# A change to a kernel

A Trainium2 kernel in Tile for eight cores. Each change is traced through the code before it is run; then its result is given, and at the end why.

## The inputs

From the reference program:

~~~python
kernel_name = 'mk_conv_seq_d2_conv_nchw512_0b164e'
~~~

The reference program's inputs, by name, type and shape, before any split over the cores:

~~~text
x: bfloat16 [8, 512, 32, 32]
L0_conv_gn_gamma: bfloat16 [512]
L0_conv_gn_beta: bfloat16 [512]
L0_conv_wq: bfloat16 [512, 512]
L0_conv_bq: bfloat16 [512]
L0_conv_wk: bfloat16 [512, 512]
L0_conv_bk: bfloat16 [512]
L0_conv_wv: bfloat16 [512, 512]
L0_conv_bv: bfloat16 [512]
L0_conv_wo: bfloat16 [512, 512]
L0_conv_bo: bfloat16 [512]
L0_conv_ln_gamma: bfloat16 [512]
L0_conv_ln_beta: bfloat16 [512]
L1_conv_gn_scale: bfloat16 [512]
L1_conv_gn_bias: bfloat16 [512]
L1_conv_qkv_w: bfloat16 [1536, 512]
L1_conv_qkv_b: bfloat16 [1536]
L1_conv_proj_w: bfloat16 [512, 512]
L1_conv_proj_b: bfloat16 [512]
~~~

## The kernel

This version passes the check below. Parts that the changes do not touch are left out, as marked.

~~~python
import math
from collections import deque
import concourse.bass as bass
from concourse import mybir
from concourse.kernels.custom_comms.operand import get_peer_info
from concourse.libnrt import PhysicalAddress, logical_to_physical_core_id
from concourse.masks import make_identity
BF = mybir.dt.bfloat16
F32 = mybir.dt.float32
ALU = mybir.AluOpType
AF = mybir.ActivationFunctionType
ENG = mybir.EngineType
P = 128
C = 512
T = 1024
NT = C // P
RMIN, RMAX = math.exp(-64.0), math.exp(40.0)
GROUPS = [list(range(8))]
def _rsqrt(nc, small, dst, src):
    lnv = small.tile([P, dst.shape[1]], F32, name="lnv", bufs=4)
    nc.scalar.activation(out=lnv[:], in_=src, func=AF.Ln)
    nc.scalar.activation(out=dst, in_=lnv[:], func=AF.Exp, scale=-0.5)
def _mean_e2(nc, small, me, stats, ct, nchunk):
    mv = small.tile([P, 2], F32, name="mv", bufs=4)
    nc.vector.bn_aggr(out=mv[:], in_=stats[:, ct, 0:nchunk, :])
# ... lines 26 to 51 stand in the diff
    nc = tc.nc
    out = outs[0]
# ... lines 54 to 65 stand in the diff
        with tc.If(flag > 0):
            _careful(tc, nc, ins, out, *shared)
def _careful(tc, nc, ins, out, wT, cvec, cvec4, ident, gmat, e0, bo_row):
    xin = ins["x"].rearrange("b (ct p) h w -> b p ct (h w)", p=P)
    ov = out.rearrange("b (m p) h w -> b p m (h w)", p=P)
    with (
        tc.sbuf_pool(name="cwork", bufs=1) as work,
        tc.sbuf_pool(name="csmall", bufs=2) as small,
        tc.psum_pool(name="cs", bufs=2) as spool,
# ... lines 75 to 84 stand in the diff
        kt = work.tile([P, NT, T], BF, name="ckt")
        v = work.tile([P, 8, C], BF, name="cv")
        ctxT = work.tile([P, NT, T], BF, name="cctxT")
        o = work.tile([P, NT, T], BF, name="co")
        def layer(src, w, gamma, beta, biasq, biask, biasv, scale):
            stats = small.tile([P, NT, 2, 6], F32, name="cstats")
            me = small.tile([P, 2, NT], F32, name="cme")
            for ct in range(NT):
# ... lines 93 to 99 stand in the diff
                    for h in range(2):
                        for ct in range(NT):
                            nc.tensor.matmul(ps[:, h * 512:(h + 1) * 512], wT[name + w][:, ct, p * P:(p + 1) * P],
                                             xn[:, ct, h * 512:(h + 1) * 512], start=ct == 0, stop=ct == NT - 1)
                    nc.scalar.activation(out=dst[:, p, :], in_=ps[:], func=AF.Identity, bias=bias(p))
            for k in range(8):
                ps = mpool.tile([P, C], F32, name="m")
                for ct in range(NT):
                    nc.tensor.matmul(ps[:], xn[:, ct, k * P:(k + 1) * P], wT["v" + w][:, ct, :], start=ct == 0, stop=ct == NT - 1)
                nc.vector.tensor_copy(out=v[:, k, :], in_=ps[:])
            for t in range(8):
                pc = apool.tile([P, 8, 64], F32, name="cA")
                den = small.tile([P, 8, 1], F32, name="cden")
                for hd in range(8):
                    p, r = hd // 2, slice(hd % 2 * 64, hd % 2 * 64 + 64)
                    ps = spool.tile([P, T], F32, name="cS")
                    for h in range(2):
                        nc.tensor.matmul(ps[:, h * 512:(h + 1) * 512], qt[r, p, t * P:(t + 1) * P], kt[r, p, h * 512:(h + 1) * 512],
                                         start=True, stop=True, tile_position=(hd % 2 * 64, 0))
                    mx = small.tile([P, 1], F32, name="cmx")
                    nc.vector.tensor_reduce(out=mx[:], in_=ps[:], axis=mybir.AxisListType.X, op=ALU.max)
                    nm = small.tile([P, 1], F32, name="cnm")
                    nc.vector.tensor_scalar(out=nm[:], in0=mx[:], scalar1=-scale, scalar2=None, op0=ALU.mult)
                    pr = small.tile([P, T], BF, name="cP")
                    nc.scalar.activation(out=pr[:], in_=ps[:], func=AF.Exp, scale=scale, bias=nm[:], accum_out=den[:, hd, :])
                    pt = tpool.tile([P, 8, P], BF, name="cT")
# ... lines 126 to 134 left out
                ctx = small.tile([P, 8, 64], BF, name="cctx")
                nc.vector.tensor_tensor(out=ctx[:], in0=pc[:], in1=rd[:].broadcast_to([P, 8, 64]), op=ALU.mult)
                pt = mpool.tile([P, NT, P], BF, name="m")
# ... lines 138 to 143 left out
        for ct in range(NT):
            nc.vector.tensor_scalar(out=xb[:, ct, :], in0=xb[:, ct, :], scalar1=cvec("L0_conv_ln_beta", ct), scalar2=None, op0=ALU.add)
        for t in range(8):
            ps = mpool.tile([P, C], F32, name="m")
            for ct in range(NT):
                nc.tensor.matmul(ps[:], ctxT[:, ct, t * P:(t + 1) * P], wT["o0"][:, ct, :], start=ct == 0, stop=False)
            nc.tensor.matmul(ps[:], e0[:], bo_row[:], start=False, stop=True)
            y = small.tile([P, C], BF, name="cy")
            st = small.tile([P, 6], F32, name="cst")
            nc.vector.bn_stats(out=st[:], in_=ps[:])
            mv = small.tile([P, 2], F32, name="cmv")
            nc.vector.bn_aggr(out=mv[:], in_=st[:])
            ve = small.tile([P, 1], F32, name="cve")
            nc.vector.tensor_scalar(out=ve[:], in0=mv[:, 1:2], scalar1=1e-5, scalar2=None, op0=ALU.add)
            rs = small.tile([P, 1], F32, name="crs")
            _rsqrt(nc, small, rs[:], ve[:])
            nc.vector.tensor_scalar(out=y[:], in0=ps[:], scalar1=mv[:, 0:1], scalar2=rs[:], op0=ALU.subtract, op1=ALU.mult)
            pt = mpool.tile([P, NT, P], BF, name="m")
            for ct in range(NT):
                nc.tensor.transpose(pt[:, ct, :], y[:, ct * P:(ct + 1) * P], ident[:])
            for ct in range(NT):
                nc.vector.scalar_tensor_tensor(out=x1[:, ct, t * P:(t + 1) * P], in0=pt[:, ct, :], scalar=cvec("L0_conv_ln_gamma", ct),
                                               in1=xb[:, ct, t * P:(t + 1) * P], op0=ALU.mult, op1=ALU.add)
        layer(x1, "1", cvec4("L1_conv_gn_scale"), cvec4("L1_conv_gn_bias"), lambda p: cvec("L1_conv_qkv_b", p),
              lambda p: cvec("L1_conv_qkv_b", 4 + p), lambda p: cvec("L1_conv_qkv_b", 8 + p), 0.125)
        for m in range(NT):
            for h in range(2):
                ps = mpool.tile([P, C], F32, name="m")
                for ct in range(NT):
                    nc.tensor.matmul(ps[:], wT["o1"][:, ct, m * P:(m + 1) * P], ctxT[:, ct, h * 512:(h + 1) * 512],
# ... lines 174 to 191 stand in the diff
    nc.gpsimd.memset(gmat[:], 1.0 / 16.0)
    nc.gpsimd.affine_select(out=gmat[:], in_=gmat[:], compare_op=ALU.is_ge, fill=0.0, base=0,
# ... lines 194 to 204 stand in the diff
        col[name] = r0
        r0 += n
# ... lines 207 to 505 stand in the diff
    def tokens(t, t0, t1):
        return t[:, 0:NT * (t1 - t0)].rearrange("p (m t) -> p m t", m=NT)
    every = {t0: work.tile([P, 7, width(t0, t1)], BF, name=f"every{t0}") for t0, t1 in ranges}
# ... lines 509 to 519 stand in the diff
        nc.vector.scalar_tensor_tensor(out=o[:, n - 2:n], in0=lo[:].broadcast_to([P, 2]), scalar=RMIN, in1=ok[:].broadcast_to([P, 2]),
                                       op0=ALU.is_ge, op1=ALU.mult)
    def all_flags(o):
        n = o.shape[1]
        ok7 = small.tile([P, 1], F32, name="ok7")
# ... lines 525 to 535 stand in the diff
    with tc.collective(replica_groups=GROUPS, shared_outs=[every[t0][:] for t0, _ in ranges], sems=len(ranges)) as cc:
        def gather(o, t0, t1):
            i = ranges.index((t0, t1))
            for arm in tc.SwitchCoreId([ENG.Pool], n=256):
                rank = arm.logical % 8
                if rank == 0:
                    if i == 0:
                        cc.wait_entry_barrier(synchronizes=[every[a][:] for a, _ in ranges])
                    inc = sum(get_peer_info(chip_peer(arm, r), arm.pa).peer_dma_mask.bit_count() for r in range(1, 8))
                    cc.wait_inc(cc.sems[i], inc, acquire=[every[t0][:]])
                else:
                    to = get_peer_info(arm.pa, chip_peer(arm, 0))
                    cc.remote_dma(every[t0][:, rank - 1, :], o[:], remote_sem=cc.sems[i], pid=to.peer_pid,
                                  routing_id=to.peer_routing_id, dma_engine_mask=to.peer_dma_mask)
# ... lines 550 to 568 stand in the diff
                                     skip_group_check=True)
                for m in range(NT):
                    nc.vector.scalar_tensor_tensor(out=tokens(o, t0, t1)[:, m, :], in0=ps[:, m, :], scalar=cvec("L1_conv_proj_b", m),
                                                   in1=x1[:, m, t0:t1], op0=ALU.add, op1=ALU.add)
                own_flag(o)
                gather(o, t0, t1)
# ... lines 575 to 579 stand in the diff
~~~

## The check

Each version is built for the chip and then run in the instruction-level simulator with its race detector on. The run must end, and the outputs must be finite and agree with the reference within bounds. A version can fail by a data race, a semaphore race, a deadlock, NaN or inf, wrong values, a read of memory that it has not written, or a refusal by the build. The simulator fills memory that was never written with NaN and refuses most reads of bytes that still belong to an earlier tile. Tile gives a tile its slot at its first write; tiles of one tag take their slots in the order in which the code first writes them, while other ready work may be reordered; a deadlock over slots is found when the kernel is built. The race detector takes semaphore waits and drains, with what follows from them, as order. Queue order serves between TensorE's matmuls and transposes, except in the row-tile case below; on another engine it does not order a compute instruction's write after an earlier compute instruction's read, whatever the distance. It also counts as data races, when nothing orders them, two engines on one PSUM bank and 32-partition quadrant, reads included; two matmuls from different row tiles of one tiling mode into one bank and quadrant; and two Pool instructions in which different Q7 cores both read or both write the same 16 partitions, the cores being counted from each operand's start partition. A wait on an engine's compute instruction covers its earlier compute instructions. Most reads of SBUF or PSUM bytes last written under another tensor's name are refused, padding included.

## Change 1, to the kernel above

~~~diff
--- before.py
+++ after.py
@@ -26,26 +26,22 @@
     nc.vector.tensor_copy(out=me[:, 0, ct:ct + 1], in_=mv[:, 0:1])
     nc.vector.scalar_tensor_tensor(out=me[:, 1, ct:ct + 1], in0=mv[:, 0:1], scalar=mv[:, 0:1], in1=mv[:, 1:2],
                                    op0=ALU.mult, op1=ALU.add)
-def _group_norm(nc, small, mpool, gmat, src, dst, me, gamma, beta):
-    pg = mpool.tile([P, 2, NT], F32, name="m")
-    nc.tensor.matmul(pg[:], gmat[:].rearrange("p a b -> p (a b)"), me[:], start=True, stop=True)
-    gm = small.tile([P, 2, NT], F32, name="gm")
-    nc.vector.tensor_copy(out=gm[:], in_=pg[:])
+def _gn_coef(nc, small, pg, gamma, beta):
+    mu = small.tile([P, NT], F32, name="mu")
+    nc.vector.tensor_copy(out=mu[:], in_=pg[:, 0, :])
     m2 = small.tile([P, NT], F32, name="m2")
-    nc.vector.tensor_tensor(out=m2[:], in0=gm[:, 0, :], in1=gm[:, 0, :], op=ALU.mult)
+    nc.vector.tensor_tensor(out=m2[:], in0=pg[:, 0, :], in1=mu[:], op=ALU.mult)
     ve = small.tile([P, NT], F32, name="ve")
-    nc.vector.scalar_tensor_tensor(out=ve[:], in0=gm[:, 1, :], scalar=1e-5, in1=m2[:], op0=ALU.add, op1=ALU.subtract)
+    nc.vector.scalar_tensor_tensor(out=ve[:], in0=pg[:, 1, :], scalar=1e-5, in1=m2[:], op0=ALU.add, op1=ALU.subtract)
     rs = small.tile([P, NT], F32, name="rs")
     _rsqrt(nc, small, rs[:], ve[:])
     a = small.tile([P, NT], F32, name="ga")
     nc.vector.tensor_tensor(out=a[:], in0=rs[:], in1=gamma, op=ALU.mult)
     t = small.tile([P, NT], F32, name="gt")
-    nc.vector.tensor_tensor(out=t[:], in0=gm[:, 0, :], in1=a[:], op=ALU.mult)
+    nc.vector.tensor_tensor(out=t[:], in0=mu[:], in1=a[:], op=ALU.mult)
     b = small.tile([P, NT], F32, name="gb")
     nc.vector.tensor_tensor(out=b[:], in0=beta, in1=t[:], op=ALU.subtract)
-    for ct in range(NT):
-        nc.vector.tensor_scalar(out=dst[:, ct, :], in0=src[:, ct, :], scalar1=a[:, ct:ct + 1], scalar2=b[:, ct:ct + 1],
-                                op0=ALU.mult, op1=ALU.add)
+    return a, b
 def input_shard_spec():
     return {}
 def kernel(tc, ins, outs):
@@ -54,12 +50,12 @@
     with tc.sbuf_pool(name="const", bufs=1) as const:
         with (
             tc.sbuf_pool(name="work", bufs=1) as work,
-            tc.sbuf_pool(name="pp", bufs=6) as pp,
+            tc.sbuf_pool(name="pp", bufs=9) as pp,
             tc.sbuf_pool(name="small", bufs=3) as small,
             tc.psum_pool(name="spool", bufs=3) as spool,
             tc.psum_pool(name="apool", bufs=1) as apool,
             tc.psum_pool(name="mpool", bufs=1) as mpool,
-            tc.manual_schedule(engines={ENG.PE, ENG.Activation}),
+            tc.manual_schedule(engines={ENG.PE, ENG.Activation, ENG.Pool}),
         ):
             unsafe, shared = _emit(tc, nc, ins, out, const, work, pp, small, spool, apool, mpool)
         flag = nc.values_load(unsafe[0:1, 0:1], min_val=0, max_val=1)
@@ -75,10 +71,10 @@
         tc.psum_pool(name="ct", bufs=1) as tpool,
         tc.psum_pool(name="ca", bufs=1) as apool,
         tc.psum_pool(name="cm", bufs=1) as mpool,
-        tc.For_i(0, 8) as b,
+        tc.For_i(0, 8) as bi,
     ):
         xb = work.tile([P, NT, T], BF, name="cxb")
-        nc.sync.dma_start(out=xb[:], in_=xin[bass.ds(b, 1)].rearrange("b p ct t -> (b p) ct t"))
+        nc.sync.dma_start(out=xb[:], in_=xin[bass.ds(bi, 1)].rearrange("b p ct t -> (b p) ct t"))
         x1 = work.tile([P, NT, T], BF, name="cx1")
         xn = work.tile([P, NT, T], BF, name="cxn")
         qt = work.tile([P, NT, T], BF, name="cqt")
@@ -93,7 +89,12 @@
                 for j in range(2):
                     nc.vector.bn_stats(out=stats[:, ct, j, :], in_=src[:, ct, j * 512:(j + 1) * 512])
                 _mean_e2(nc, small, me, stats, ct, 2)
-            _group_norm(nc, small, mpool, gmat, src, xn, me, gamma, beta)
+            pg = mpool.tile([P, 2, NT], F32, name="m")
+            nc.tensor.matmul(pg[:], gmat[:].rearrange("p a b -> p (a b)"), me[:], start=True, stop=True)
+            a, b = _gn_coef(nc, small, pg, gamma, beta)
+            for ct in range(NT):
+                nc.vector.tensor_scalar(out=xn[:, ct, :], in0=src[:, ct, :], scalar1=a[:, ct:ct + 1], scalar2=b[:, ct:ct + 1],
+                                        op0=ALU.mult, op1=ALU.add)
             for dst, name, bias in ((qt, "q", biasq), (kt, "k", biask)):
                 for p in range(NT):
                     ps = spool.tile([P, T], F32, name="cS")
@@ -174,18 +175,67 @@
                                      start=ct == 0, stop=ct == NT - 1)
                 nc.vector.scalar_tensor_tensor(out=o[:, m, h * 512:(h + 1) * 512], in0=ps[:], scalar=cvec("L1_conv_proj_b", m),
                                                in1=x1[:, m, h * 512:(h + 1) * 512], op0=ALU.add, op1=ALU.add)
-        nc.sync.dma_start(out=ov[bass.ds(b, 1)].rearrange("b p m t -> (b p) m t"), in_=o[:])
+        nc.sync.dma_start(out=ov[bass.ds(bi, 1)].rearrange("b p m t -> (b p) m t"), in_=o[:])
+class Work:
+    def __init__(self):
+        self.items = []
+        self.done = {}
+        self.g = 0
+    def push(self, keys, fn, cost, deps=()):
+        self.items.append((keys, fn, cost, [d if isinstance(d, tuple) and isinstance(d[1], int) and isinstance(d[0], tuple) else (d, 1) for d in deps]))
+    def run(self, item):
+        self.items.remove(item)
+        for key, _ in item[3]:
+            self.need(key)
+        item[1]()
+        for key in item[0]:
+            self.done[key] = self.g
+    def need(self, key):
+        while key not in self.done:
+            item = next((i for i in self.items if key in i[0]), None)
+            assert item is not None, key
+            self.run(item)
+    def fill(self, most):
+        for item in self.items:
+            if item[2] <= most and all(k in self.done and self.done[k] + d <= self.g for k, d in item[3]):
+                self.run(item)
+                return item[2]
+        return 0.0
+    def drain(self):
+        while self.items:
+            self.run(self.items[0])
+JOBS = [(p, t0, 256) for p in range(4) for t0 in (0, 256)]
+JOBS += [(p, 512, 256) for p in range(4)]
+JOBS += [(p, t0, 128) for t0 in (768, 896) for p in range(4)]
+LAST = 896
+def _job_start(t):
+    return t // 2 * 256 if t < 6 else t * P
 def _emit(tc, nc, ins, out, const, work, pp, small, spool, apool, mpool):
     xb = work.tile([P, NT, T], BF, name="xb")
     pid = nc.sync.partition_id()
     xin = ins["x"].rearrange("b (ct p) h w -> b ct p (h w)", p=P)
     for ct in range(NT):
         nc.sync.dma_start(out=xb[:, ct, :], in_=xin[bass.ds(pid, 1), ct].rearrange("b p t -> (b p) t"))
+    wsrc = [
+        ("q0", ins["L0_conv_wq"], 0), ("k0", ins["L0_conv_wk"], 0), ("v0", ins["L0_conv_wv"], 0), ("o0", ins["L0_conv_wo"], 0),
+        ("q1", ins["L1_conv_qkv_w"], 0), ("k1", ins["L1_conv_qkv_w"], C), ("v1", ins["L1_conv_qkv_w"], 2 * C),
+        ("o1", ins["L1_conv_proj_w"], 0),
+    ]
+    wT = {}
+    for name, src, r0 in wsrc:
+        wT[name] = const.tile([P, NT, C], BF, name="wT_" + name)
+        for ct in range(NT):
+            nc.sync.dma_start_transpose(out=wT[name][:, ct, :], in_=src[r0:r0 + C, ct * P:(ct + 1) * P])
     rows = [
         ("L0_conv_gn_gamma", 4), ("L0_conv_gn_beta", 4), ("L0_conv_bq", 4), ("L0_conv_bk", 4),
         ("L0_conv_bv", 4), ("L0_conv_ln_gamma", 4), ("L0_conv_ln_beta", 4),
         ("L1_conv_gn_scale", 4), ("L1_conv_gn_bias", 4), ("L1_conv_qkv_b", 12), ("L1_conv_proj_b", 4),
     ]
+    nrow = sum(n for _, n in rows)
+    vrows = [const.tile([16, P], BF, name="vrow0"), const.tile([nrow - 16, P], BF, name="vrow1")]
+    col = {}
+    r0 = 0
+    nc.scalar.preload_act_table_set("natural_log_exp_and_others")
     ident = const.tile([P, P], BF, name="ident")
     make_identity(nc, ident[:])
     gmat = const.tile([P, 8, 16], F32, name="gmat")
@@ -194,11 +244,6 @@
                             pattern=[[-16, 8], [0, 16]], channel_multiplier=1)
     nc.gpsimd.affine_select(out=gmat[:], in_=gmat[:], compare_op=ALU.is_ge, fill=0.0, base=15,
                             pattern=[[16, 8], [0, 16]], channel_multiplier=-1)
-    nc.scalar.preload_act_table_set("natural_log_exp_and_others")
-    nrow = sum(n for _, n in rows)
-    vrows = [const.tile([16, P], BF, name="vrow0"), const.tile([nrow - 16, P], BF, name="vrow1")]
-    col = {}
-    r0 = 0
     for i, (name, n) in enumerate(rows):
         eng, part, off = (nc.scalar, vrows[0], 0) if i < 4 else (nc.gpsimd, vrows[1], 16)
         eng.dma_start(out=part[r0 - off:r0 - off + n, :], in_=ins[name].rearrange("(n p) -> n p", p=P))
@@ -207,299 +252,286 @@
     bo_row = const.tile([P, C], BF, name="bo_row")
     nc.vector.memset(bo_row[:], 0.0)
     nc.gpsimd.dma_start(out=bo_row[0:1, :], in_=ins["L0_conv_bo"].rearrange("(a n) -> a n", a=1))
-    wsrc = [
-        ("q0", ins["L0_conv_wq"][:, :]), ("k0", ins["L0_conv_wk"][:, :]),
-        ("v0", ins["L0_conv_wv"][:, :]), ("o0", ins["L0_conv_wo"][:, :]),
-        ("q1", ins["L1_conv_qkv_w"][0:C, :]), ("k1", ins["L1_conv_qkv_w"][C:2 * C, :]),
-        ("v1", ins["L1_conv_qkv_w"][2 * C:3 * C, :]), ("o1", ins["L1_conv_proj_w"][:, :]),
-    ]
-    wn, wT = {}, {}
-    for name, src in wsrc:
-        wn[name] = work.tile([P, NT, C], BF, name="wn", bufs=4)
-        nc.sync.dma_start(out=wn[name][:], in_=src.rearrange("(ot p) c -> p ot c", p=P))
-        wT[name] = const.tile([P, NT, C], BF, name="wT_" + name)
     e0 = const.tile([P, P], BF, name="e0")
     nc.vector.memset(e0[:], 0.0)
     nc.vector.memset(e0[0:1, :], 1.0)
+    gsum = const.tile([P, 8, 16], F32, name="gsum")
+    nc.vector.tensor_scalar(out=gsum[:], in0=gmat[:], scalar1=1.0 / T, scalar2=None, op0=ALU.mult)
     cols = const.tile([P, nrow], F32, name="cols")
+    bo_all = const.tile([P, C], F32, name="bo_all")
     def cvec(name, i):
         return cols[:, col[name] + i:col[name] + i + 1]
     def cvec4(name, off=0):
         return cols[:, col[name] + off:col[name] + off + 4]
-    def ps_big(dt=F32):
-        return spool.tile([P, 2, 512] if dt == F32 else [P, 4, 512], dt, name="S")
+    def ps_big():
+        return spool.tile([P, 2, 512], F32, name="S")
     def ps_misc(shape, dt=F32):
         return mpool.tile(shape, dt, name="m")
-    def transpose_weight(name, evac):
-        ps = ps_big(BF)
-        for ct in range(NT):
-            for ot in range(NT):
-                nc.tensor.transpose(ps[:, ct, ot * P:(ot + 1) * P], wn[name][:, ot, ct * P:(ct + 1) * P], ident[:])
-        evac(out=wT[name][:], in_=ps[:])
+    def warm(n):
+        ps = ps_big()
+        for i in range(n):
+            nc.tensor.matmul(ps[:, i % 2, :], ident[:], bo_zero[:], start=True, stop=True)
     def load_cols(part):
         c0, n = (0, 16) if part == 0 else (16, nrow - 16)
-        psv = mpool.tile([P, n], BF, name="m")
+        psv = ps_misc([P, n], BF)
         nc.tensor.transpose(psv[:], vrows[part][:], ident[0:n, 0:n])
         nc.vector.tensor_copy(out=cols[:, c0:c0 + n], in_=psv[:])
+    def apply_gn(src, dst, a, b):
+        for h in range(2):
+            s = slice(h * 512, h * 512 + 512)
+            for ct in range(NT):
+                if ct == 3:
+                    nc.scalar.activation(out=dst[:, ct, s], in_=src[:, ct, s], func=AF.Identity, scale=a[:, ct:ct + 1], bias=b[:, ct:ct + 1])
+                else:
+                    nc.vector.tensor_scalar(out=dst[:, ct, s], in0=src[:, ct, s], scalar1=a[:, ct:ct + 1], scalar2=b[:, ct:ct + 1],
+                                            op0=ALU.mult, op1=ALU.add)
     qt = work.tile([P, NT, T], BF, name="qt")
     kt = work.tile([P, NT, T], BF, name="kt")
     vx = work.tile([P, 8, 8, 65], BF, name="vx")
     nc.vector.memset(vx[:, :, :, 64:65], 1.0)
     ctxT = work.tile([P, NT, T], BF, name="ctxT")
-    rall = work.tile([P, 2, 16, 4], F32, name="rall")
-    def run_layer(xn, w, biasq, biask, biasv, scale, on_range, tail, before_v):
-        done = set()
-        queue = deque()
-        def gen_qk(dst, wt, bias, p, h):
-            ps = ps_misc([P, 512])
-            for ct in range(NT):
-                nc.tensor.matmul(ps[:], wt[:, ct, p * P:(p + 1) * P], xn[:, ct, h * 512:(h + 1) * 512],
-                                 start=ct == 0, stop=ct == NT - 1)
-                if ct == NT - 1:
-                    nc.vector.tensor_scalar(out=dst[:, p, h * 512:(h + 1) * 512], in0=ps[:], scalar1=bias(p), scalar2=None, op0=ALU.add)
-                yield 1.0
-        def lead_qk(dst, wt, bias, p, evac):
+    rall = work.tile([P, 2, 64], F32, name="rall")
+    bo_zero = const.tile([P, C], BF, name="bo_zero")
+    nc.vector.memset(bo_zero[:], 0.0)
+    def run_layer(xn, w, biasq, biask, biasv, scale, on_range, tail, after_qk):
+        wk = Work()
+        def qk(dst, wt, bias, p, h, ps):
+            for ct in range(NT):
+                nc.tensor.matmul(ps, wt[:, ct, p * P:(p + 1) * P], xn[:, ct, h * 512:(h + 1) * 512], start=ct == 0, stop=ct == NT - 1)
+        def put(dst, bias, p, h, ps, on_act):
+            o = dst[:, p, h * 512:(h + 1) * 512]
+            if on_act:
+                nc.scalar.activation(out=o, in_=ps, func=AF.Identity, bias=bias(p))
+            else:
+                nc.vector.tensor_scalar(out=o, in0=ps, scalar1=bias(p), scalar2=None, op0=ALU.add)
+        def qk_item(dst, wt, bias, p, h):
+            def fn():
+                ps = ps_misc([P, 512])
+                qk(dst, wt, bias, p, h, ps[:])
+                put(dst, bias, p, h, ps[:], False)
+            return fn
+        def lead_qk(h):
             ps = ps_big()
-            for h in range(2):
-                for ct in range(NT):
-                    nc.tensor.matmul(ps[:, h, :], wt[:, ct, p * P:(p + 1) * P], xn[:, ct, h * 512:(h + 1) * 512],
-                                     start=ct == 0, stop=ct == NT - 1)
-            o = dst[:, p, :].rearrange("p (a b) -> p a b", a=2)
-            if evac == 0:
-                nc.vector.tensor_scalar(out=o, in0=ps[:], scalar1=bias(p), scalar2=None, op0=ALU.add)
-            else:
-                nc.scalar.activation(out=o, in_=ps[:], func=AF.Identity, bias=bias(p))
-        def lead_v(k2, evac):
+            order = [(qt, "q", biasq, False), (kt, "k", biask, True)]
+            for i, (dst, name, bias, on_act) in enumerate(order if h == 0 else order[::-1]):
+                qk(dst, wT[name + w], bias, 0, h, ps[:, i, :])
+                put(dst, bias, 0, h, ps[:, i, :], on_act)
+        def lead_v(k2):
             ps = ps_big()
             for e in range(2):
                 k = 2 * k2 + e
                 for ct in range(NT):
                     nc.tensor.matmul(ps[:, e, :], xn[:, ct, k * P:(k + 1) * P], wT["v" + w][:, ct, :], start=ct == 0, stop=ct == NT - 1)
-            o = vx[:, 2 * k2:2 * k2 + 2, :, 0:64]
-            i = ps[:].rearrange("p e (h d) -> p e h d", d=64)
-            if evac == 0:
-                nc.vector.tensor_copy(out=o, in_=i)
-            else:
-                nc.scalar.copy(out=o, in_=i)
-        def gen_ctxT(parts):
-            ps = ps_misc([P, 2, 256], BF)
-            for n, (ctx, p, q) in enumerate(parts):
-                for j in range(2):
-                    nc.tensor.transpose(ps[:, n, j * P:(j + 1) * P], ctx[:, 2 * j:2 * j + 2, :].rearrange("p a b -> p (a b)"), ident[:])
-                    if n == len(parts) - 1 and j == 1:
-                        for m, (_, pm, qm) in enumerate(parts):
-                            nc.vector.tensor_scalar(out=ctxT[:, pm, qm * 256:(qm + 1) * 256], in0=ps[:, m, :], scalar1=biasv(pm),
-                                                    scalar2=None, op0=ALU.add)
-                    yield 0.25
-        def push(key, gen):
-            queue.append((key, gen))
-        def step():
-            key, gen = queue[0]
-            try:
-                return next(gen)
-            except StopIteration:
-                queue.popleft()
-                done.add(key)
-                return 0.0
-        def need(key):
-            while key not in done:
-                assert queue, key
-                step()
-        def fill(budget):
-            while queue and budget > 0:
-                c = step()
-                if c == 0.0:
-                    break
-                budget -= c
-        lead_qk(qt, wT["q" + w], biasq, 0, 0)
-        lead_qk(kt, wT["k" + w], biask, 0, 1)
-        before_v()
-        for k2 in range(4):
-            lead_v(k2, k2 % 2)
+            nc.vector.tensor_copy(out=vx[:, 2 * k2:2 * k2 + 2, :, 0:64], in_=ps[:].rearrange("p e (h d) -> p e h d", d=64))
+        def ctx_item(parts):
+            def fn():
+                nt = parts[0][3]
+                ps = ps_misc([P, len(parts), nt], BF)
+                for n, (ctx, p, t0, _) in enumerate(parts):
+                    for j in range(nt // P):
+                        nc.tensor.transpose(ps[:, n, j * P:(j + 1) * P], ctx[:, 2 * j:2 * j + 2, :].rearrange("p a b -> p (a b)"), ident[:])
+                for n, (_, p, t0, _) in enumerate(parts):
+                    nc.vector.tensor_scalar(out=ctxT[:, p, t0:t0 + nt], in0=ps[:, n, :], scalar1=biasv(p), scalar2=None, op0=ALU.add)
+            return fn
+        for p in range(1, 4):
+            for n, dst, bias, h in (("k", kt, biask, 0), ("k", kt, biask, 1), ("q", qt, biasq, 0)):
+                wk.push([(n, p, h)], qk_item(dst, wT[n + w], bias, p, h), 1.0)
+        for p in range(1, 4):
+            wk.push([("q", p, 1)], qk_item(qt, wT["q" + w], biasq, p, 1), 1.0)
         for h in range(2):
-            done.update({("q", 0, h), ("k", 0, h)})
-        for k in range(8):
-            done.add(("v", k))
-        for p in range(1, 4):
-            push(("k", p, 0), gen_qk(kt, wT["k" + w], biask, p, 0))
-            push(("k", p, 1), gen_qk(kt, wT["k" + w], biask, p, 1))
-            push(("q", p, 0), gen_qk(qt, wT["q" + w], biasq, p, 0))
-        for p in range(1, 4):
-            push(("q", p, 1), gen_qk(qt, wT["q" + w], biasq, p, 1))
-        jobs = [(p, q) for p in range(4) for q in range(2)]
-        jobs += [(p, q) for q in range(2, 4) for p in range(4)]
-        units = [(p, q, u) for p, q in jobs for u in range(4)]
+            wk.done.update({("q", 0, h): -9, ("k", 0, h): -9})
+        units = [(p, t0, nt, u) for p, t0, nt in JOBS for u in range(nt // 64)]
+        n_units = len(units)
         ptile = {}
         acc = {}
         pend = []
         def emit_s(i):
-            p, q, u = units[i]
-            need(("q", p, q // 2))
-            need(("k", p, u // 2))
+            p, t0, nt, u = units[i]
+            ne = 512 // nt
+            wk.need(("q", p, t0 // 512))
+            wk.need(("k", p, u * ne // 4))
             s = ps_big()
-            for e in range(2):
+            for e in range(ne):
                 for h in range(2):
-                    k = 2 * u + e
-                    nc.tensor.matmul(s[:, h, e * 256:(e + 1) * 256], kt[h * 64:(h + 1) * 64, p, k * P:(k + 1) * P],
-                                     qt[h * 64:(h + 1) * 64, p, q * 256:(q + 1) * 256], start=True, stop=True,
+                    k = ne * u + e
+                    nc.tensor.matmul(s[:, h, e * nt:(e + 1) * nt], kt[h * 64:(h + 1) * 64, p, k * P:(k + 1) * P],
+                                     qt[h * 64:(h + 1) * 64, p, t0:t0 + nt], start=True, stop=True,
                                      tile_position=(h * 64, 0), skip_group_check=True)
-            pt = pp.tile([P, 2, 2, 256], BF, name="pt")
-            nc.scalar.activation(out=pt[:].rearrange("p a b c -> p a (b c)"), in_=s[:], func=AF.Exp, scale=scale)
+            pt = pp.tile([P, 2, 512], BF, name="pt")
+            nc.scalar.activation(out=pt[:], in_=s[:], func=AF.Exp, scale=scale)
             ptile[i] = pt
         def emit_av(i):
-            p, q, u = units[i]
+            p, t0, nt, u = units[i]
+            ne, nj = 512 // nt, nt // 64
             pt = ptile.pop(i)
             if u == 0:
                 acc[0] = apool.tile([P, 4, 65], F32, name="acc")
             a = acc[0]
-            for e in range(2):
-                k = 2 * u + e
-                need(("v", k))
-                for j in range(4):
+            for e in range(ne):
+                k = ne * u + e
+                for j in range(nj):
                     qc, h = j // 2, j % 2
-                    nc.tensor.matmul(a[:, j, :], pt[:, h, e, qc * P:(qc + 1) * P], vx[:, k, 2 * p + h, :],
+                    c0 = e * nt + qc * P
+                    nc.tensor.matmul(a[:, j, :], pt[:, h, c0:c0 + P], vx[:, k, 2 * p + h, :],
                                      start=(k == 0 and j == 0), stop=(k == 7), skip_group_check=True)
-            if u == 3:
-                n = jobs.index((p, q))
-                r = rall[:, int(w), n, :].rearrange("p (a b) -> p a b", b=1)
-                nc.vector.reciprocal(out=r, in_=a[:, :, 64:65])
-                ctx = small.tile([P, 4, 64], BF, name="ctx", bufs=10)
-                nc.vector.tensor_tensor(out=ctx[:], in0=a[:, :, 0:64], in1=r.broadcast_to([P, 4, 64]), op=ALU.mult)
-                pend.append((ctx, p, q))
-                if len(pend) == 2 or (q == 3 and p >= 2):
-                    push(("c", p, q), gen_ctxT(pend[:]))
+            if u == nj - 1:
+                c0 = sum(m // 64 for _, _, m in JOBS[:JOBS.index((p, t0, nt))])
+                r = rall[:, int(w), c0:c0 + nj].rearrange("p (a b) -> p a b", b=1)
+                nc.vector.reciprocal(out=r, in_=a[:, 0:nj, 64:65])
+                ctx = small.tile([P, 4, 64], BF, name="ctx", bufs=8)
+                nc.vector.tensor_tensor(out=ctx[:, 0:nj, :], in0=a[:, 0:nj, 0:64], in1=r.broadcast_to([P, nj, 64]), op=ALU.mult)
+                pend.append((ctx, p, t0, nt))
+                if sum(x[3] for x in pend) == 512 or (t0 == LAST and p >= 2):
+                    wk.done[("x", p, t0)] = wk.g
+                    wk.push([("c", x[1], x[2]) for x in pend], ctx_item(pend[:]), 0.25, [("x", p, t0)])
                     pend.clear()
                 if p == 3:
-                    if q == 1:
-                        on_range(push, 0, 512)
-                    elif q == 2:
-                        on_range(push, 512, 768)
+                    if t0 == 256:
+                        on_range(wk, 0, 512)
+                    elif 256 < t0 < LAST:
+                        on_range(wk, t0, t0 + nt)
+        lead_qk(0)
+        lead_qk(1)
+        after_qk()
         emit_s(0)
         emit_s(1)
-        n = len(units)
-        for g in range(n // 2):
-            for i in (2 * g + 2, 2 * g + 3):
-                if i < n:
-                    emit_s(i)
-            emit_av(2 * g)
-            emit_av(2 * g + 1)
-            if g < n // 2 - 2:
-                fill(4.0)
-            elif g == n // 2 - 2:
-                while queue:
-                    step()
-                finish = tail()
-        while queue:
-            step()
+        lead_v(0)
+        for k2 in range(1, 4):
+            emit_s(k2 + 1)
+            lead_v(k2)
+        emit_s(5)
+        ns, na = 6, 0
+        while na < n_units:
+            wk.g += 1
+            for _ in range(2):
+                if ns < n_units:
+                    emit_s(ns)
+                    ns += 1
+            wk.fill(0.3)
+            lag = 6 if ns < 20 else 4 if ns < 36 else 2
+            if ns >= n_units:
+                lag = max(0, ns - na - 2)
+            while ns - na > lag:
+                if na == n_units - 1:
+                    wk.drain_but_last = True
+                    while len(wk.items):
+                        wk.run(wk.items[0])
+                    finish = tail()
+                emit_av(na)
+                na += 1
+            if na < n_units - 2:
+                wk.fill(1.0)
+        wk.drain()
         finish()
     stats0 = work.tile([P, NT, 2, 6], F32, name="stats0")
     me0 = work.tile([P, 2, NT], F32, name="me0")
     junk = work.tile([P, T], BF, name="junk")
-    for ct in (0, 2):
+    for ct in (2,):
         nc.scalar.activation(out=junk[:], in_=xb[:, ct, :], func=AF.Identity, scale=1.0 / T, accum_out=me0[:, 0, ct:ct + 1])
         nc.scalar.activation(out=junk[:], in_=xb[:, ct, :], func=AF.Square, scale=1.0 / 32.0, accum_out=me0[:, 1, ct:ct + 1])
-    for ct in (1, 3):
+    for ct in (0, 1, 3):
         for j in range(2):
             nc.vector.bn_stats(out=stats0[:, ct, j, :], in_=xb[:, ct, j * 512:(j + 1) * 512])
         _mean_e2(nc, small, me0, stats0, ct, 2)
+    warm(8)
     load_cols(0)
-    transpose_weight("q0", nc.scalar.copy)
-    transpose_weight("k0", nc.vector.tensor_copy)
+    warm(6)
     xn = work.tile([P, NT, T], BF, name="xn")
-    _group_norm(nc, small, mpool, gmat, xb, xn, me0, cvec4("L0_conv_gn_gamma"), cvec4("L0_conv_gn_beta"))
+    gm = gmat[:].rearrange("p a b -> p (a b)")
+    gs = gsum[:].rearrange("p a b -> p (a b)")
+    pg = ps_misc([P, 2, NT])
+    nc.tensor.matmul(pg[:], gm, me0[:], start=True, stop=True)
+    warm(8)
+    apply_gn(xb, xn, *_gn_coef(nc, small, pg, cvec4("L0_conv_gn_gamma"), cvec4("L0_conv_gn_beta")))
     xres = xb
-    def before_v0():
-        transpose_weight("v0", nc.scalar.copy)
+    def after_qk0():
         load_cols(1)
-        transpose_weight("o0", nc.scalar.copy)
+        ps = ps_misc([P, C])
+        nc.tensor.matmul(ps[:], e0[:], bo_row[:], start=True, stop=True)
+        nc.vector.tensor_copy(out=bo_all[:], in_=ps[:])
         for ct in range(NT):
             nc.gpsimd.tensor_scalar(out=xres[:, ct, :], in0=xb[:, ct, :], scalar1=cvec("L0_conv_ln_beta", ct), scalar2=None, op0=ALU.add)
+        for t0, t1 in RANGES:
+            nc.gpsimd.memset(every[t0][:], 1.0)
     x1 = work.tile([P, NT, T], BF, name="x1")
-    stats1 = work.tile([P, NT, 4, 6], F32, name="stats1")
-    def ln_rows(ps, t, on_act=False):
-        st = small.tile([P, 6], F32, name="lst")
-        nc.vector.bn_stats(out=st[:], in_=ps)
-        mv = small.tile([P, 2], F32, name="lmv")
-        nc.vector.bn_aggr(out=mv[:], in_=st[:])
-        ve = small.tile([P, 1], F32, name="lve")
-        nc.vector.tensor_scalar(out=ve[:], in0=mv[:, 1:2], scalar1=1e-5, scalar2=None, op0=ALU.add)
-        rs = small.tile([P, 1], F32, name="lrs")
-        _rsqrt(nc, small, rs[:], ve[:])
-        y = small.tile([P, 512], BF, name="ly", bufs=8)
-        if on_act:
+    stats1 = work.tile([P, NT, 3, 6], F32, name="stats1")
+    me1 = work.tile([P, 3, 2, NT], F32, name="me1")
+    ys = {}
+    def proj0_item(t):
+        def fn():
+            ps = ps_misc([P, 512])
+            for ct in range(NT):
+                nc.tensor.matmul(ps[:], ctxT[:, ct, t * P:(t + 1) * P], wT["o0"][:, ct, :], start=ct == 0, stop=ct == NT - 1)
+            z = small.tile([P, 512], BF, name="lz", bufs=2)
+            nc.vector.tensor_tensor(out=z[:], in0=ps[:], in1=bo_all[:], op=ALU.add)
+            st = small.tile([P, 6], F32, name="lst")
+            nc.vector.bn_stats(out=st[:], in_=z[:])
+            mv = small.tile([P, 2], F32, name="lmv")
+            nc.vector.bn_aggr(out=mv[:], in_=st[:])
+            rs = small.tile([P, 1], F32, name="lrs")
+            nc.gpsimd.tensor_scalar(out=rs[:], in0=mv[:, 1:2], scalar1=1e-5, scalar2=-0.5, op0=ALU.add, op1=ALU.pow)
+            y = small.tile([P, 512], BF, name="ly", bufs=6)
+            nc.vector.tensor_scalar(out=y[:], in0=z[:], scalar1=mv[:, 0:1], scalar2=rs[:], op0=ALU.subtract, op1=ALU.mult)
+            ys[t] = y
+        return fn
+    def ln0(t0, t1, end=False):
+        n = (t1 - t0) // P
+        ps = ps_misc([P, NT, t1 - t0], BF)
+        for ct in range(NT):
+            for j in range(n):
+                nc.tensor.transpose(ps[:, ct, j * P:(j + 1) * P], ys[t0 // P + j][:, ct * P:(ct + 1) * P], ident[:])
+        i = 1 if t0 == 768 else 2
+        for c in range(NT):
+            nc.vector.scalar_tensor_tensor(out=x1[:, c, t0:t1], in0=ps[:, c, :], scalar=cvec("L0_conv_ln_gamma", c),
+                                           in1=xres[:, c, t0:t1], op0=ALU.mult, op1=ALU.add,
+                                           accum_out=me1[:, i, 0, c:c + 1] if t0 >= 768 else None)
+            if end:
+                nc.scalar.activation(out=junk[:, 0:t1 - t0], in_=x1[:, c, t0:t1], func=AF.Square, accum_out=me1[:, i, 1, c:c + 1])
+        if t0 < 768:
+            for c in range(NT):
+                nc.vector.bn_stats(out=stats1[:, c, t0 // 256, :], in_=x1[:, c, t0:t1])
+        elif not end:
+            for c in range(NT):
+                nc.vector.scalar_tensor_tensor(out=junk[:, 0:t1 - t0], in0=x1[:, c, t0:t1], scalar=1.0, in1=x1[:, c, t0:t1],
+                                               op0=ALU.mult, op1=ALU.mult, accum_out=me1[:, i, 1, c:c + 1])
+        if t0 == 512:
+            for c in range(NT):
+                _mean_e2(nc, small, me1[:, 0], stats1, c, 3)
+            nc.vector.tensor_scalar(out=me1[:, 0], in0=me1[:, 0], scalar1=0.75, scalar2=None, op0=ALU.mult)
+    def on_range0(wk, t0, t1):
+        for t in range(t0 // P, t1 // P):
+            wk.push([("p", t)], proj0_item(t), 1.0, [("c", p, _job_start(t)) for p in range(4)])
+        for a in range(t0, t1, 256):
+            b = min(a + 256, t1)
+            wk.push([("l", a)], lambda a=a, b=b: ln0(a, b), 0.25, [(("p", t), 2) for t in range(a // P, b // P)])
+    def tail0():
+        pb = ps_big()
+        ps = pb[:, 0, :]
+        t = LAST // P
+        nc.tensor.matmul(ps, e0[:], bo_row[:], start=True, stop=False)
+        for ct in range(3):
+            nc.tensor.matmul(ps, ctxT[:, ct, t * P:(t + 1) * P], wT["o0"][:, ct, :], start=False, stop=False)
+        def finish():
+            nc.tensor.matmul(ps, ctxT[:, 3, t * P:(t + 1) * P], wT["o0"][:, 3, :], start=False, stop=True)
+            warm(10)
+            st = small.tile([P, 6], F32, name="lst")
+            nc.vector.bn_stats(out=st[:], in_=ps)
+            mv = small.tile([P, 2], F32, name="lmv")
+            nc.vector.bn_aggr(out=mv[:], in_=st[:])
+            ve = small.tile([P, 1], F32, name="lve")
+            nc.vector.tensor_scalar(out=ve[:], in0=mv[:, 1:2], scalar1=1e-5, scalar2=None, op0=ALU.add)
+            rs = small.tile([P, 1], F32, name="lrs")
+            _rsqrt(nc, small, rs[:], ve[:])
             nm = small.tile([P, 1], F32, name="lnm")
             nc.vector.tensor_scalar(out=nm[:], in0=mv[:, 0:1], scalar1=rs[:], scalar2=-1.0, op0=ALU.mult, op1=ALU.mult)
-            nc.scalar.activation(out=y[:], in_=ps, func=AF.Identity, scale=rs[:], bias=nm[:])
-        else:
-            nc.vector.tensor_scalar(out=y[:], in0=ps, scalar1=mv[:, 0:1], scalar2=rs[:], op0=ALU.subtract, op1=ALU.mult)
-        ys[t] = y
-    def gen_proj0(t):
-        ps = ps_misc([P, 512])
-        for ct in range(NT):
-            nc.tensor.matmul(ps[:], ctxT[:, ct, t * P:(t + 1) * P], wT["o0"][:, ct, :], start=ct == 0, stop=False)
-            yield 1.0
-        nc.tensor.matmul(ps[:], e0[:], bo_row[:], start=False, stop=True)
-        ln_rows(ps[:], t)
-        yield 1.0
-    def tail0():
-        ps = ps_big()
-        for e in range(2):
-            t = 6 + e
-            nc.tensor.matmul(ps[:, e, :], e0[:], bo_row[:], start=True, stop=False)
-            for ct in range(3):
-                nc.tensor.matmul(ps[:, e, :], ctxT[:, ct, t * P:(t + 1) * P], wT["o0"][:, ct, :], start=False, stop=False)
-        def finish():
-            for e in range(2):
-                t = 6 + e
-                nc.tensor.matmul(ps[:, e, :], ctxT[:, 3, t * P:(t + 1) * P], wT["o0"][:, 3, :], start=False, stop=True)
-            for name in ("q1", "k1"):
-                transpose_weight(name, nc.scalar.copy)
-            for e in range(2):
-                ln_rows(ps[:, e, :], 6 + e, on_act=e == 0)
-            for _ in gen_ln0(768, 1024):
-                pass
+            y = small.tile([P, 512], BF, name="ly", bufs=6)
+            nc.vector.tensor_scalar(out=y[:, 0:256], in0=ps[:, 0:256], scalar1=mv[:, 0:1], scalar2=rs[:], op0=ALU.subtract, op1=ALU.mult)
+            nc.scalar.activation(out=y[:, 256:512], in_=ps[:, 256:512], func=AF.Identity, scale=rs[:], bias=nm[:])
+            ys[t] = y
+            ln0(LAST, T, end=True)
+            warm(4)
         return finish
-    ys = {}
-    def gen_ln0(t0, t1):
-        ps = ps_misc([P, NT, 256], BF)
-        for ct in range(NT):
-            for j in range(2):
-                y = ys[t0 // P + j]
-                nc.tensor.transpose(ps[:, ct, j * P:(j + 1) * P], y[:, ct * P:(ct + 1) * P], ident[:])
-                if ct == NT - 1 and j == 1:
-                    for c in range(NT):
-                        nc.vector.scalar_tensor_tensor(out=x1[:, c, t0:t1], in0=ps[:, c, :], scalar=cvec("L0_conv_ln_gamma", c),
-                                                       in1=xres[:, c, t0:t1], op0=ALU.mult, op1=ALU.add)
-                    for c in range(NT):
-                        nc.vector.bn_stats(out=stats1[:, c, t0 // 256, :], in_=x1[:, c, t0:t1])
-                yield 0.25
-    def on_range0(push, t0, t1):
-        for a in range(t0, t1, 256):
-            for t in range(a // P, a // P + 2):
-                push(("p", t), gen_proj0(t))
-            push(("l", a), gen_ln0(a, a + 256))
-    run_layer(xn, "0", lambda p: cvec("L0_conv_bq", p), lambda p: cvec("L0_conv_bk", p), lambda p: cvec("L0_conv_bv", p),
-              64.0 ** -0.25, on_range0, tail0, before_v0)
-    transpose_weight("v1", nc.scalar.copy)
-    xn1 = work.tile([P, NT, T], BF, name="xn")
-    me1 = work.tile([P, 2, NT], F32, name="me1")
-    for ct in range(NT):
-        _mean_e2(nc, small, me1, stats1, ct, 4)
-    _group_norm(nc, small, mpool, gmat, x1, xn1, me1, cvec4("L1_conv_gn_scale"), cvec4("L1_conv_gn_bias"))
-    def before_v1():
-        transpose_weight("o1", nc.vector.tensor_copy)
-    ranges = [(0, 512), (512, 768), (768, 1024)]
-    ov = out.rearrange("b (m p) h w -> b p m (h w)", p=P)
-    def gen_proj1(o, m, t0, t1):
-        ps = ps_misc([P, t1 - t0])
-        for ct in range(NT):
-            nc.tensor.matmul(ps[:], wT["o1"][:, ct, m * P:(m + 1) * P], ctxT[:, ct, t0:t1], start=ct == 0, stop=ct == NT - 1)
-            if ct == NT - 1:
-                nc.vector.scalar_tensor_tensor(out=tokens(o, t0, t1)[:, m, :], in0=ps[:], scalar=cvec("L1_conv_proj_b", m),
-                                               in1=x1[:, m, t0:t1], op0=ALU.add, op1=ALU.add)
-                if m == 3:
-                    gather(o, t0, t1)
-            yield (t1 - t0) / 512.0
+    ranges = RANGES
     tlast = ranges[-1][0]
     def width(t0, t1):
         return NT * (t1 - t0) + (2 if t0 == tlast else 0)
@@ -509,11 +541,20 @@
     ones = const.tile([P, 1], F32, name="ones")
     nc.vector.memset(ones[:], 1.0)
     unsafe = const.tile([1, 1], mybir.dt.int32, name="unsafe")
+    run_layer(xn, "0", lambda p: cvec("L0_conv_bq", p), lambda p: cvec("L0_conv_bk", p), lambda p: cvec("L0_conv_bv", p),
+              64.0 ** -0.25, on_range0, tail0, after_qk0)
+    xn1 = work.tile([P, NT, T], BF, name="xn")
+    pg = ps_misc([P, 2, NT])
+    for i in range(3):
+        nc.tensor.matmul(pg[:], gm if i == 0 else gs, me1[:, i], start=i == 0, stop=i == 2)
+    warm(8)
+    apply_gn(x1, xn1, *_gn_coef(nc, small, pg, cvec4("L1_conv_gn_scale"), cvec4("L1_conv_gn_bias")))
+    ov = out.rearrange("b (m p) h w -> b p m (h w)", p=P)
     def own_flag(o):
         hi = small.tile([P, 1], F32, name="rhi")
         lo = small.tile([P, 1], F32, name="rlo")
-        nc.vector.tensor_reduce(out=hi[:], in_=rall[:].rearrange("p a b c -> p (a b c)"), axis=mybir.AxisListType.X, op=ALU.max)
-        nc.vector.tensor_reduce(out=lo[:], in_=rall[:].rearrange("p a b c -> p (a b c)"), axis=mybir.AxisListType.X, op=ALU.min)
+        nc.vector.tensor_reduce(out=hi[:], in_=rall[:].rearrange("p a b -> p (a b)"), axis=mybir.AxisListType.X, op=ALU.max)
+        nc.vector.tensor_reduce(out=lo[:], in_=rall[:].rearrange("p a b -> p (a b)"), axis=mybir.AxisListType.X, op=ALU.min)
         ok = small.tile([P, 1], F32, name="rok")
         nc.vector.tensor_scalar(out=ok[:], in0=hi[:], scalar1=RMAX, scalar2=None, op0=ALU.is_le)
         n = o.shape[1]
@@ -525,11 +566,9 @@
         nc.vector.tensor_reduce(out=ok7[:], in_=every[tlast][:, :, n - 1], axis=mybir.AxisListType.X, op=ALU.min)
         ok8 = small.tile([P, 1], F32, name="ok8")
         nc.vector.tensor_tensor(out=ok8[:], in0=ok7[:], in1=o[:, n - 1:n], op=ALU.mult)
-        ps = mpool.tile([1, 1], F32, name="m")
+        ps = ps_misc([1, 1])
         nc.tensor.matmul(ps[:], ok8[:], ones[:], start=True, stop=True)
         nc.vector.tensor_scalar(out=unsafe[:], in0=ps[:], scalar1=127.5, scalar2=None, op0=ALU.is_lt)
-    for t0, t1 in ranges:
-        nc.gpsimd.memset(every[t0][:], 1.0)
     def chip_peer(arm, rank):
         node = arm.node_id_4
         return PhysicalAddress.from_phys(logical_to_physical_core_id(arm.logical - arm.logical % 8 + rank, node), node_id=node)
@@ -550,19 +589,36 @@
             nc.sync.dma_start(out=ov[0, :, :, t0:t1], in_=tokens(o, t0, t1))
             for b in range(1, 8):
                 nc.sync.dma_start(out=ov[b, :, :, t0:t1], in_=tokens(every[t0][:, b - 1, :], t0, t1))
-        def on_range1(push, t0, t1):
+        def proj1_item(o, ms, t0, t1):
+            def fn():
+                n = t1 - t0
+                ps = ps_misc([P, len(ms), n])
+                for i, m in enumerate(ms):
+                    for ct in range(NT):
+                        nc.tensor.matmul(ps[:, i, :], wT["o1"][:, ct, m * P:(m + 1) * P], ctxT[:, ct, t0:t1], start=ct == 0, stop=ct == NT - 1)
+                for i, m in enumerate(ms):
+                    nc.vector.scalar_tensor_tensor(out=tokens(o, t0, t1)[:, m, :], in0=ps[:, i, :], scalar=cvec("L1_conv_proj_b", m),
+                                                   in1=x1[:, m, t0:t1], op0=ALU.add, op1=ALU.add)
+                if ms[-1] == 3:
+                    gather(o, t0, t1)
+            return fn
+        def on_range1(wk, t0, t1):
             o = work.tile([P, width(t0, t1)], BF, name=f"o{t0}")
-            for m in range(NT):
-                push(("p", m, t0), gen_proj1(o, m, t0, t1))
+            step = 512 // (t1 - t0)
+            deps = [("c", p, s) for p in range(4) for _, s, _ in JOBS if t0 <= s < t1]
+            for m in range(0, NT, step):
+                wk.push([("p", m, t0)], proj1_item(o, list(range(m, m + step)), t0, t1), 1.0, deps)
         def tail1():
-            t0, t1 = 768, 1024
+            t0, t1 = ranges[-1]
+            n = t1 - t0
             o = work.tile([P, width(t0, t1)], BF, name=f"o{t0}")
             pb = ps_big()
-            ps = pb[:].rearrange("p a (b c) -> p (a b) c", b=2)
+            ps = pb[:].rearrange("p a (b c) -> p (a b) c", c=n)
+            per = 512 // n
             for ct in range(3):
                 for m in range(NT):
                     nc.tensor.matmul(ps[:, m, :], wT["o1"][:, ct, m * P:(m + 1) * P], ctxT[:, ct, t0:t1],
-                                     start=(ct == 0 and m % 2 == 0), stop=False, skip_group_check=True)
+                                     start=(ct == 0 and m % per == 0), stop=False, skip_group_check=True)
             def finish():
                 for m in range(NT):
                     nc.tensor.matmul(ps[:, m, :], wT["o1"][:, 3, m * P:(m + 1) * P], ctxT[:, 3, t0:t1], start=False, stop=True,
@@ -575,5 +631,6 @@
                 all_flags(o)
             return finish
         run_layer(xn1, "1", lambda p: cvec("L1_conv_qkv_b", p), lambda p: cvec("L1_conv_qkv_b", 4 + p),
-                  lambda p: cvec("L1_conv_qkv_b", 8 + p), 0.125, on_range1, tail1, before_v1)
+                  lambda p: cvec("L1_conv_qkv_b", 8 + p), 0.125, on_range1, tail1, lambda: None)
     return unsafe, (wT, cvec, cvec4, ident, gmat, e0, bo_row)
+RANGES = [(0, 512), (512, 768), (768, 896), (896, 1024)]
~~~

### Trace

1. Hunks in order.
 - `_group_norm` becomes `_gn_coef`, which reads `pg` in PSUM directly and returns `a, b`.
 - `pp` goes from 6 to 9 buffers, and Pool joins `manual_schedule`.
 - `_careful` renames its loop variable to `bi` and inlines the norm.
 - New: class `Work`, `JOBS`, `_job_start`.
 - Weights arrive by `dma_start_transpose`; `wn` goes.
 - `gsum`, `bo_all`, `bo_zero`, `warm` and `apply_gn` are added; `rall` becomes `[P, 2, 64]`.
 - `run_layer` is rewritten with 256- and 128-token jobs.
 - `proj0_item` takes its rsqrt on Pool; `ln0` uses `accum_out`; `me1` is `[P,3,2,NT]`.
 - There are four ranges, so four `every`, four `o` and four semaphores. `proj1_item` and `tail1` are regrouped.

2. `_gn_coef`. Could a Vector instruction take two PSUM inputs? `m2` reads `pg[:, 0, :]` and `mu` (SBUF); `ve` reads `pg[:, 1, :]` and `m2` (SBUF). Each has one PSUM input, the most that the Trainium skill's PSUM page allows. The arithmetic is unchanged. In `_careful`, `a, b` are locals of `layer`, and both DMAs use `bass.ds(bi, 1)`.

3. Weight layout. Formerly `wT[:, ct, ot*P..]` held the transpose of `wn[:, ot, ct*P..]`, so c on partitions and o along the row. Now `src[r0:r0+C, ct*P:(ct+1)*P]`, 512 by 128, is transposed into `[128, 512]`: the same layout. The row offsets 0, C and 2C match the old slices. The old plain SP load into a BF tile shows a 2-byte source, since HWDGE does not cast. The DMA page asks for HWDGE, an SBUF destination, two bytes and partitions in multiples of 16; all hold. All 32 transposes are on SP, so there is one stream. Remote DMA comes only after layer 1 projections, which depend on these weights on the same core, and Tile serializes transposes against remote sends.

4. Names before use. `warm` reads `bo_zero` and `ident`; `bo_zero` is memset before `warm(8)` is called. `every` is built before `run_layer(xn, "0", ...)`, and `after_qk0` memsets it inside that call. `RANGES` is a module name read at call time. `bo_all` is e0ᵀ·bo_row: row 0 of `e0` is ones, so every partition gets bo. `gsum` is gmat/1024.

5. Job counts. Eight 256 jobs of 4 units, four more of 4, eight 128 jobs of 2: 32+16+16 = 64 units. The `rall` columns sum to 8·4+4·4+8·2 = 64, so both layers fill it before `own_flag` reads it. For nt=128, ne=4 and nj=2; k = 4u+e covers 0..7, and `need(("k", p, u * ne // 4))` gives half u, which holds k 4u..4u+3. For nt=256 it gives u//2, also right.

6. Score banks: `s[:, h, ...]` puts row tile 0 in the first bank and row tile 64 in the second, so different row tiles never meet in a bank. In `acc`, 4·65·4 = 1040 bytes lie in one bank; only k=0, j=0 has start, and later columns find clear bits and overwrite. With nt=128 only `a[:, 0:2]` is written and read, and ctx transposes read `ctx[:, 0:2, :]` only. No unwritten byte is read.

7. The main loop and slots. Before the loop ns=6. Trip 1 emits units 6 and 7, so 8 `pt` live, under 9, then two AVs. At ns=20 the lag falls to 4, at ns=36 to 2. The end: ns=64 with na=60 gives lag 2, na=62; next lag is 0, unit 62 runs, then at na=63 the items drain and `tail()` is set, then unit 63. Thus `finish` is defined. The tail's S tile occupies one of three slots, and no later `emit_s` competes.

8. Could ctx (8 slots) or ly (6) lock up against the fixed PE order? A ctx item becomes ready one trip after its "x" mark, and `fill(0.3)` takes one cheap item per trip, while ctx items arrive at most about every four trips. With T the trip after unit 31's AV: c at T+1, p0..p3 at T+2..T+5, l0 at T+5, l256 at T+7. Four `ly` live at most. p4 and p5 come at T+10 and T+11, l512 at T+13, p6 about T+14, l768 at T+16 ahead of the drain. No cycle of slots appears. The one `m` slot is used in code order, each tile evacuated before the next needs it.

9. Keys. `_job_start` gives 0, 0, 256, 256, 512, 512, 768 for t=0..6, matching the "c" keys. `(("p", t), 2)` is recognised as key plus delay; `("x", p, t0)` has a string first, so it gets delay 1. The 896 jobs push ct 0..2 at p=2 and ct 3 at p=3; `tail0` reads ct 0..2 after the drain, `finish` reads ct 3 after the second drain.

10. Statistics for layer 1. `stats1` indices are 0, 1, 2 for t0 = 0, 256, 512. At 512, mean and E² over 768 tokens are scaled by 0.75, which is sum/1024. Slots 1 and 2 hold raw sums and use `gs` = gm/1024. Slot 1 gets both rows from DVE `accum_out`, slot 2 gets sums from DVE and squares from ACT. All 24 columns are written before the three accumulating matmuls. Is the accumulator of `scalar_tensor_tensor` with op1 mult a sum? The Trainium skill does not say for that form; a product would spoil one eighth of E². The use fits a sum, but this stays a residual risk.

11. Two engines on one bank. In `tail0`'s `finish`, DVE reads `ps[:, 0:256]` and ACT reads `ps[:, 256:512]`, the same bank, with no data dependence between them. A collision would be a data race, reads included. Tile's bank tracker serializes any same-bank pair of two engines within a tensor, and both accesses are to `pb`. In `lead_qk` DVE and ACT read different banks. `warm(10)` writes another S tile.

12. Pool in program order: constants and DMAs, four in-place `xres` scalings, four memsets, seven small rsqrt instructions, then the gathers. The in-place `xb` write follows the `apply_gn` reads in the code, so Tile records the WAR dependencies. Rsqrt reads `mv` in SBUF, not PSUM, and all operands start at partition 0, so Q7 cores keep to their own partitions. `ALU.pow` legality on Pool is not stated by the Trainium skill.

13. Collective. Rank 0's Pool can stall in `wait_inc`, but after that gather only later gathers follow on its Pool, and peers need only the entry barrier, taken at i=0. The `proj1_item` items keep list order among themselves, so gathers occur in range order. Each range has its own semaphore and `every` tile. `tlast` becomes 896 with width 514, consistent in `o`, `every` and `all_flags`. The send code itself is unchanged apart from the count.

14. `proj1_item`: ps is 2 KiB at every range; each m closes its four-matmul group before the next starts, so a later start only clears bits of finished data. `tail1`: c=128 gives four m in one bank, start only at ct=0, m=0, the first issued; the others overwrite on clear bits and then accumulate.

15. Weighing. No certain fault was found. The riskiest new access is the DVE/ACT split read of one PSUM bank in `finish`, closed by Tile's same-tensor bank serialization of `ps`. Remaining doubt is in the DVE accumulator's meaning and the Pool `pow`. The forecast is a pass.

Verdict before the run: it passes the check (chance of passing: 76 in 100).

### Result

The version was refused by the build.

~~~text
AssertionError: tensor_scalar on nc.gpsimd: op0=add and op1=pow must each be one of bypass, add, subtract, mult, max, min, is_equal, is_gt, is_ge, is_le, is_lt, the Pool engine's TENSOR_SCALAR op set (neuron-cc: NCC_IXCG966 "Instruction engine check failed (Pool)"; a bit-vector op pair is a Vector-engine-only form there, NCC_IBIR766). not_equal and the bit-vector ops run on nc.vector.tensor_scalar; divide, pow, mod and abs_max on neither engine's tensor_scalar
~~~

## Trying a fix

The build refuses a `tensor_scalar` on `nc.gpsimd` with `op0=add` and `op1=pow`; the message's list for Pool has `add` but not `pow`, and it rules `pow` out on the Vector form too. The only printed line with `ALU.pow` is in `proj0_item`: it takes `mv[:, 1:2]`, adds 1e-5 and raises the sum to -0.5 into `rs`. The change set this off by replacing the old `ln_rows` chain, a Vector add followed by `_rsqrt`. Step 12 only left the legality of `pow` open. A repair must give `rs` the same inverse square root without `pow` in a `tensor_scalar`, so moving the line to `nc.vector` is no cure. The change's own `tail0` still computes add, Ln and Exp with `_rsqrt`; the same form fits here. No other printed line uses `pow`.

~~~diff
--- before.py
+++ after.py
@@ -470,5 +470,7 @@
             nc.vector.bn_aggr(out=mv[:], in_=st[:])
             rs = small.tile([P, 1], F32, name="lrs")
-            nc.gpsimd.tensor_scalar(out=rs[:], in0=mv[:, 1:2], scalar1=1e-5, scalar2=-0.5, op0=ALU.add, op1=ALU.pow)
+            ve = small.tile([P, 1], F32, name="lve")
+            nc.vector.tensor_scalar(out=ve[:], in0=mv[:, 1:2], scalar1=1e-5, scalar2=None, op0=ALU.add)
+            _rsqrt(nc, small, rs[:], ve[:])
             y = small.tile([P, 512], BF, name="ly", bufs=6)
             nc.vector.tensor_scalar(out=y[:], in0=z[:], scalar1=mv[:, 0:1], scalar2=rs[:], op0=ALU.subtract, op1=ALU.mult)
~~~

The add is a plain Vector op, and Ln and Exp already run in this kernel, so the refused pair is gone. ScalarE now carries two small instructions per projection, in code order behind earlier score exponentials; `lve`, `lrs` and `lnv` are each released by the next step of the chain, so no slot cycle arises. The tags exist already in `tail0`, so space stays as it was. What remains is a hidden fault, chiefly the `accum_out` of `scalar_tensor_tensor`, which the build had not reached. Chance of passing: 77 in 100.

The patched version passed the check.

The pass confirms that the refused pair was the only fault that this check finds; the patched version was not run on a chip. The patch cures the fault: the pair is gone and `rs` still holds the inverse square root of variance plus 1e-5. It gives up one part of the change, the Pool rsqrt in `proj0_item`, whose Ln and Exp now stand in ScalarE's fixed order among the score exponentials. The printed lines show no other place to mend.

## Why change 1 failed

The rule comes from the build's message: both ops of a Pool `tensor_scalar` must be in that engine's set for the instruction. It is applied when the instruction is created, so no schedule and no data matter. Before the change this value went through `_rsqrt`, as Ln and Exp on ScalarE, so the site asked Pool for no power.

On a chip. The build refuses this version, so no program exists and nothing reaches a chip.

The trace in hindsight. Step 12 reached the right line and let it go: it left the legality of `ALU.pow` on Pool open, and step 15 counted that as mere doubt beside a forecast of a pass. The printed code showed that the passing kernel's visible lines use no `pow` at all: all three printed rsqrt sites (`_group_norm`, `ln_rows` and `_careful`) went through `_rsqrt`, and Pool's visible compute calls were only memset, `affine_select` and one-op `tensor_scalar` with add. So nothing vouched for the new pair, and it deserved to rank first.

Step 15 also ranked the split PSUM read in `finish` as riskiest, although step 11 had closed it.

Step 2's "The arithmetic is unchanged" holds. Step 8's finding of no lock-up and step 10's sum reading of `accum_out` could not be tested by the failing run, which stopped at the build. The patched version keeps the `accum_out` lines and the loop and passed the check, with ScalarE in place of Pool in the projection's chain.

Step 8's trip numbers are off. Trip 15 brings `ns` to 36, so the lag drops to 2 and units 30 to 33 all get their AV there. With T as that trip itself, not the one after it, c to l256 come as written, but p4 and p5 come at T+9 and T+10, l512 at T+12, p6 at T+13 and l768 at T+15, still ahead of the drain.

Step 13 is wrong that rank 0's Pool can stall in `wait_inc`. As called here, `cc.wait_inc` only announces the count and holds no engine; this core's later accesses to the buffer in `acquire=` wait for it. Step 12's four in-place `xres` "scalings" are additions of beta.

To carry over. When a change moves arithmetic to another engine with a new op, check each op of the pair against that engine's set for that instruction. For `tensor_scalar` the message allows no `pow` on Pool or on Vector; `_rsqrt`, which the kernel already used, built and passed here.
